# A change to a kernel

A Trainium2 kernel in raw Bass. Each change is traced through the code before it is run; then its result is given, and at the end why.

## The inputs

From the reference program:

~~~python
kernel_name = 'mk_xattn_ffn_d2_seqx_r4_84d180'
~~~

The reference program's inputs, by name, type and shape:

~~~text
x: float32 [2, 1024, 256]
ctx_1024: float32 [2, 154, 256]
mask_Bx1xSxS2_ik1: int32 [2, 1, 1024, 154]
L0_xattn_Wq: float32 [256, 256]
L0_xattn_Wk: float32 [256, 256]
L0_xattn_Wv: float32 [256, 256]
L0_ffn_w1: float32 [1024, 256]
L0_ffn_b1: float32 [1024]
L0_ffn_w2: float32 [256, 1024]
L0_ffn_b2: float32 [256]
L1_xattn_wq: float32 [256, 256]
L1_xattn_wk: float32 [256, 256]
L1_xattn_wv: float32 [256, 256]
L1_xattn_wo: float32 [256, 256]
L1_xattn_bq: float32 [256]
L1_xattn_bk: float32 [256]
L1_xattn_bv: float32 [256]
L1_xattn_bo: float32 [256]
L1_ffn_w1: float32 [1024, 256]
L1_ffn_b1: float32 [1024]
L1_ffn_w2: float32 [256, 1024]
L1_ffn_b2: float32 [256]
~~~

## The kernel

This version passes the check below. Parts that the changes do not touch are left out, as marked.

~~~python
from contextlib import ExitStack
import concourse.bass as bass
from concourse import mybir
ALU = mybir.AluOpType
ACT = mybir.ActivationFunctionType
AX_X = mybir.AxisListType.X
F32 = mybir.dt.float32
F32R = mybir.dt.float32r
BF16 = mybir.dt.bfloat16
F16 = mybir.dt.float16
F8 = mybir.dt.float8e4
I16 = mybir.dt.int16
# ... lines 13 to 15 left out
B, S, D = 2, 1024, 256
# ... lines 17 to 19 left out
H, HD = 16, 16
F = 1024
DC = D // P
FC = F // P
TB = 512
NBLK = B * S // TB
BPB = S // TB
TPB = TB // P
TPS = S // P
NT = B * S // P
HG = 4
QD = P // HG
NG = H // HG
GF = HG * HD
NQ = H * HD // P
UNITS = 10
DVE_INT = ((0, 1, 2), (0, 4), (0, 4), ())
LN_EPS = 1e-5
Q_EPS = 1e-8
RN = 1.5 * 2.0 ** 23
SHIFT = 17.0
CAP = 1.1128637547917594e36
def layers_kernel(nc, x, ctxT, maskT, ident, groupsel, wq0, wk0T, wv0T, w1_0, b1_0, w2_0, b2_0,
                  wq1T, wk1T, wv1T, wo1T, bq1, bk1, bv1, bo1, w1_1T, b1_1, w2_1T, b2_1, out):
    with ExitStack() as ctx:
# ... lines 45 to 51 left out
        def sem(name):
            return ctx.enter_context(nc.semaphore(name))
        def ring(engine, name, n=1):
            s = sem(name)
            credits[engine].append((s, n))
            credit_of[name] = n
            return s
        def done(s, n):
            return n + credit_of.get(s.name, 0)
# ... lines 61 to 84 left out
        hid = big[:].rearrange("p (m t) -> p m t", m=FC)
        exps = big[:, 0:10240].rearrange("p (u h t) -> p u h t", u=UNITS, h=2)
# ... lines 87 to 114 left out
        probs = r3[:, 2048:3328].rearrange("p (t n) -> p t n", n=KA + QD)
# ... lines 116 to 119 left out
        hqi = [a.bitcast(I16).rearrange("p (m t) -> p m t", m=FC) for a in (r4[:], r2[:, 2048:4096])]
        qT = r4[:].rearrange("p (b g t) -> p b g t", b=2, g=NQ)
        w1qT = r4[:, 0:1024].bitcast(BF16).rearrange("p (c f) -> p c f", c=DC)
        w2qT = sb("w2qT", [P, FC, D], BF16)
        xnTh = rounded_view("xnTh", [P, DC, TB])
        xnT = sb("xnT", [P, DC, TB])
        xnTl = sb("xnTl", [P, DC, TB], F32R)
# ... lines 127 to 133 left out
        sw2, rw2 = sb("sw2", [P, DC]), sb("rw2", [P, DC])
        s2c, bqc = sb("s2c", [P, DC]), sb("bqc", [P, DC])
# ... lines 136 to 138 left out
        sc = sb("sc", [P, 8])
        s1w, r1w, b1i = sb("s1w", [P, FC]), sb("r1w", [P, FC]), sb("b1i", [P, FC])
        hmx, hm8 = sb("hmx", [P, FC, 3]), sb("hm8", [P, FC])
        sc2 = sb("sc2", [P, FC])
# ... lines 143 to 148 left out
        bq1c, bk1c = sb("bq1c", [P, NQ]), sb("bk1c", [P, NQ])
        bv1c, bo1row, bosum = sb("bv1c", [P, DC]), sb("bo1row", [P, D]), sb("bosum", [P, D])
        bks = sb("bks", [P, NG])
        ctxr = sb("ctxr", [P, B, DC, QD])
        kz = sb("kz", [P, B, NG, KA + QD])
        vhead = sb("vhead", [P, B, H, QD])
        vpack = sb("vpack", [P, B, NG, QD])
        mask = sb("mask", [P, 2, B * S], U8)
        rden = sb("rden", [P, TPB, H])
        bo2 = sb("bo2", [2 * QD, D], F32R)
# ... lines 159 to 163 left out
        d_k0, d_q0, d_v0, d_f0, d_mask, d_l1, d_w2e, d_f1, stored = (
            sem(n) for n in ("d_k0", "d_q0", "d_v0", "d_f0", "d_mask", "d_l1", "d_w2e", "d_f1", "stored"))
        d_x = [sem(f"d_x{blk}") for blk in range(NBLK)]
        passed = sem("passed")
        raw_zero, pool_const, dve_const = sem("raw_zero"), sem("pool_const"), sem("dve_const")
        warm_ok, g_cent = sem("warm_ok"), sem("g_cent")
        p_k, p_v, p_g, p_ke, p_ve, p_ge = (sem("p_" + n) for n in ("k", "v", "g", "ke", "ve", "ge"))
        w_abs, w_s, w_sc, w_rn, w_q, w_T, w_ev = (
            sem("w_" + n) for n in ("abs", "s", "sc", "rn", "q", "T", "ev"))
        k_zero, k_sel, k_col, k_ctxr, k_mm, kz_act, kz_dve, v_mm, v_bias, v_ev, m_ok, e_w2, e_b2, e_hi, e_lo, wq_hi, wq_lo = (
            sem(n) for n in ("k_zero", "k_sel", "k_col", "k_ctxr", "k_mm", "kz_act", "kz_dve", "v_mm", "v_bias", "v_ev", "m_ok", "e_w2", "e_b2",
                             "e_hi", "e_lo", "wq_hi", "wq_lo"))
        class Norm:
            def __init__(self, n, copier):
                self.stats, self.mv = ring("dve", f"ln{n}_stats"), ring("dve", f"ln{n}_mv")
                self.nmean = ring("pool", f"ln{n}_nmean")
                self.var, self.rstd, self.nmr, self.xn = (sem(f"ln{n}_{s}") for s in ("var", "rstd", "nmr", "xn"))
                self.T = ring("pe", f"ln{n}_T", TPB)
                self.xnT = ring(copier, f"ln{n}_xnT", 2)
                self.xnTl = ring("dve", f"ln{n}_xnTl", 2)
        LN = [Norm(n, "act") for n in range(4)]
        a_rmax, a_nmax, a_rinv, a_scaled, a_pad = (sem("a_" + n) for n in ("rmax", "nmax", "rinv", "scaled", "pad"))
        a_T, a_xT, a_alpha, a_prob, a_PT, a_RT, a_rT, a_mT, a_VR, a_AV, a_x1 = (
            sem("a_" + n) for n in ("T", "xT", "alpha", "prob", "PT", "RT", "rT", "mT", "VR", "AV", "x1"))
        s_chain, s_col, g_T, s_max, g_bc, s_cols, s_in_ok, s_hid_ok = (
            sem(n) for n in ("s_chain", "s_col", "g_T", "s_max", "g_bc", "s_cols", "s_in_ok", "s_hid_ok"))
# ... lines 190 to 196 stand in the diff
                                        (("qk", UNITS), ("pv", 4), ("OT", 2), ("aT", 2), ("op", 2)))
        t_exp, t_oT, t_aTe = ring("act", "t_exp", 2), ring("act", "t_oT", 2), sem("t_aTe")
        t_msk, t_rden = sem("t_msk"), sem("t_rden")
        t_attn, t_x3 = ring("dve", "t_attn", 1), ring("dve", "t_x3", 1)
        f_mm, f_h8 = ring("pe", "f_mm", 1), ring("act", "f_h8", 4)
        f_out = ring("pe", "f_out", 2 * TPB)
        f_y16, f_y = ring("dve", "f_y16", 2), ring("dve", "f_y", TPB)
        def held(eng):
            eng.sem_inc(passed, 1)
        def once(w, k):
            return w[:, k, :].rearrange("p (g r f) -> p g r f", r=2, f=GF)[:, :, 0, :]
        def head_of(g, t):
            return 2 * HG * (g // 2) + 2 * t + g % 2
        def rest_exps(blk):
            return exps if blk % 2 else rest_even
        def cols2(i):
            return slice(2 * P * i, 2 * P * (i + 1))
        def turn_bank(i, blk):
            return 4 + 2 * i if blk else 2 + i
        def query_bank(g, blk):
            return 6 + g if blk else 2 + g
        def slot_of(g, t):
            return t ^ g
        def pack_of(g, s):
# ... lines 221 to 225 left out
        def converted(blk, half, by_dve):
            return sum((m in DVE_INT[b]) == by_dve for b in range(blk + 1) for m in range(FC)
# ... lines 228 to 230 left out
        def tiles(blk, j=0, n=1):
# ... lines 232 to 236 left out
        def norm_block_stats(dve, ln, blk):
# ... lines 238 to 246 left out
            nc.vector.tensor_scalar(ve[:, tiles(blk, 0, TPB)], mv[:, :, 1], LN_EPS, None, ALU.add).then_inc(ln.var, 1)
        def norm_rstd(pool, ln, blk):
            sl = tiles(blk, 0, TPB)
            pool.wait_ge(ln.mv, done(ln.mv, TPB * blk + TPB))
            nc.gpsimd.tensor_tensor(nmean[:, sl], mv[:, :, 0], minus[:], ALU.mult).then_inc(ln.nmean, 1)
# ... lines 252 to 255 left out
            nc.gpsimd.tensor_tensor(nmr[:, sl], nmean[:, sl], rstd[:, sl], ALU.mult).then_inc(ln.nmr, 1)
        def norm_apply(act, ln, src, t, j):
            act.wait_ge(ln.T, done(ln.T, t + 1 - TPB))
            nc.scalar.activation(stage[:, j, :], src[:, bass.ds(t, 1), :], ACT.Identity, bias=nmr[:, bass.ds(t, 1)],
                                 scale=rstd[:, bass.ds(t, 1)]).then_inc(ln.xn, 1)
# ... lines 261 to 272 left out
        def _(sp):
# ... lines 274 to 276 left out
            def load_x(blk):
                sp.dma_start(x_sb[:, TPB * blk:TPB * (blk + 1), :],
                             x[TB * blk:TB * (blk + 1), :].rearrange("(t p) d -> p t d", p=P)).then_inc(d_x[blk], 16)
# ... lines 280 to 311 left out
            for j in range(HG):
                sp.dma_start(mraw[QD * j:QD * j + KR, 1, :], maskT[KA:NK, :]).then_inc(d_mask, 16)
# ... lines 314 to 323 left out
        def _(pe):
# ... lines 325 to 329 left out
            for _ in range(7):
                mm(bank(7, TB), warm_t[:, 0:P], warm_t, start=True, stop=True)
# ... lines 332 to 355 left out
            def packed_values_projection(b):
                if b == 0:
                    pe.wait_ge(k_ctxr, B)
                for k in range(DC):
                    for j in range(TPB):
                        last = mm(ps[QD * j:QD * (j + 1), 7, D * b:D * (b + 1)], ctxr[:, b, k, :], wv0_sb[:, k, :],
                                  start=(k == 0), stop=(k == DC - 1), skip_group_check=True, tile_position=(0, QD * j))
# ... lines 363 to 382 left out
            def rest_turn(b):
                pe.wait_ge(a_xT, min(2 * b + 4, NT // 2))
                for j in range(TPB):
                    last = mm(ps[QD * j:QD * (j + 1), 0, 0:P], probs[:, TPB * (b % 2) + j, KA:KA + QD], idf[:], start=True,
                              stop=True, skip_group_check=True, tile_position=(0, QD * j))
                last.then_inc(a_RT, 1)
            def rest_values0(b):
# ... lines 390 to 394 left out
                for j in range(TPB):
                    row = slice(QD * j, QD * (j + 1))
# ... lines 397 to 470 left out
            def rest_values_projection(b):
                for a in range(2):
                    for k in range(DC):
                        for s in range(HG):
                            pair = [8 * a + 2 * (s ^ (2 * a + (n ^ (s % 2)))) + (n ^ (s % 2)) for n in range(2)]
                            at = 256 + 64 * b + 32 * a
                            last = mm(ps[QD * s:QD * (s + 1), 6, at:at + 32].rearrange("p (n d) -> p n d", d=HD),
# ... lines 478 to 481 left out
                                      tile_position=(0, QD * s))
# ... lines 483 to 487 left out
            def spread_max(n, at):
                pe.wait_ge(s_col, n)
                nc.tensor.transpose(ps[0:1, at, 0:P], sc[:, 0:1], idf[:]).then_inc(g_T, 1)
                pe.wait_ge(s_max, n)
                mm(ps[:, at, P:P + 1], ones_sb[0:1, :], sc[0:1, 1:2], start=True, stop=True).then_inc(g_bc, 1)
# ... lines 493 to 518 left out
            def first(pair, ms):
                for m in ms:
                    u = FC * pair + m
                    if u == 4:
                        pe.wait_ge(v_ev, 4)
                        pe.wait_ge(q_bo, 3)
# ... lines 525 to 528 left out
                    for h in range(2):
                        t = TB * (2 * pair + h)
                        for k in range(DC):
                            last = mm(bank(hidden_bank(u) + h, TB), w1qT[:, k, m * P:(m + 1) * P], xqT[:, k, t:t + TB],
# ... lines 533 to 555 left out
            def warm(n):
                for _ in range(n):
                    mm(bank(7, TB), idb[:], w2qT[:, 0:2, :].rearrange("p m d -> p (m d)"), start=True, stop=True)
# ... lines 559 to 564 left out
            pe.wait_ge(s_hid_ok, 1)
            def second(blk, half):
                if half == 0 and blk > 1:
                    pe.wait_ge(c_x2, blk - 1)
                pe.wait_ge(c_hq, done(c_hq, 2 * blk + half + 1))
                for m in range(FC // 2 * half, FC // 2 * (half + 1)):
                    for c in range(DC):
                        last = mm(bank(out_banks(blk) + c, TB), w2qT[:, m, c * P:(c + 1) * P], hq[:, blk % 2, m, :],
                                  start=(m == 0), stop=(m == FC - 1))
                        if m == FC - 1:
                            last.then_inc(c_mm, 1)
# ... lines 576 to 582 left out
            def queries(g, blk):
# ... lines 584 to 588 left out
                for n, (w, r, k) in enumerate(terms):
                    last = mm(bank(query_bank(g, blk), TB), w[:, k, g * P:(g + 1) * P], r[:, k, :],
                              start=(n == 0), stop=(n == len(terms) - 1))
                last.then_inc(q_mm, 1)
            def rest_scores(b, blk):
                for g in range(NG):
                    if g % 2 == 0:
                        pe.wait_ge(t_exp, done(t_exp, UNITS * (blk - 1) + UNITS - 1 + g // 2))
                        pe.wait_ge(q_ok, NQ * blk + (g // 2 + 1 if blk else NQ))
                    for t in range(HG):
                        row, s = slice(QD * t, QD * (t + 1)), slot_of(g, t)
                        last = mm(ps[QD * s:QD * (s + 1), g, :], kz[row, b, g, KA:KA + QD], qT[row, blk % 2, g // 2, :],
                                  start=True, stop=True, skip_group_check=True, tile_position=(QD * t, QD * s))
                    if g % 2:
                        last.then_inc(t_qk, 1)
            def scores(g, b, blk):
                pe.wait_ge(t_exp, done(t_exp, UNITS * blk + 2 * g + 2))
                for j in range(HG):
                    row = slice(QD * j, QD * (j + 1))
                    m = mm(bank(j, TB), kz[row, b, g, 0:KA], qT[row, blk % 2, g // 2, :], start=True, stop=True)
                    if j % 2:
                        m.then_inc(t_qk, 1)
            def rest_values(blk):
                b = blk // BPB
                for g in range(NG):
                    if g == 2:
                        pe.wait_ge(q_ok, NQ * min(blk + 2, NBLK))
                    for t in range(HG):
                        s = slot_of(g, t)
                        row = slice(QD * s, QD * (s + 1))
                        last = mm(ps[QD * t:QD * (t + 1), 4 + g, :], vpack[row, b, pack_of(g, s), :],
                                  rest_exps(blk)[row, g // 2, g % 2, :], start=(g > 1), stop=(g < 2),
                                  skip_group_check=True, tile_position=(QD * s, QD * t))
                    if g == 1:
                        last.then_inc(t_pv, 1)
            def values(half, blk):
                b = blk // BPB
                pe.wait_ge(t_msk, UNITS * blk + 6 + 4 * half)
                if half == 0:
                    pe.wait_ge(t_x3, done(t_x3, 2 * blk))
                    pe.wait_ge(t_aTe, 2 * blk)
                    if blk == 0:
                        pe.wait_ge(c_x2, NBLK)
                for g in (2 * half, 2 * half + 1):
                    for j in range(HG):
                        last = mm(ps[QD * j:QD * (j + 1), 4 + g, :], vhead[:, b, head_of(g, j), :],
                                  exps[:, 2 + 2 * g + j // 2, j % 2, :], start=(half == 0), stop=(half == 1),
                                  skip_group_check=True, tile_position=(0, QD * j))
# ... lines 637 to 652 left out
            def out_bias(i, blk):
                pe.wait_ge(q_bo, 4)
                pe.wait_ge(t_attn, done(t_attn, 2 * blk + i + 1))
                mm(ps[:, 5 + 2 * i, :], ones_sb[0:2 * QD, :].bitcast(F32R),
                   bo2[:].unsqueeze(1).broadcast_to((2 * QD, 2, D)), start=True, stop=False, skip_group_check=True)
# ... lines 658 to 669 left out
            def turn(i, blk):
                if blk == 0:
                    pe.wait_ge(s_hid_ok, 1)
                elif blk == 1:
                    pe.wait_ge(c_x2, NBLK - 1 + i)
                else:
                    pe.wait_ge(t_aTe, 2 * (blk - 2) + i + 1)
                for jj in range(2):
                    j = 2 * i + jj
                    pe.wait_ge(LN[2].xn, TPB * blk + j + 1)
                    for c in range(DC):
                        at = P * (2 * c + jj)
                        last = nc.tensor.transpose(ps[:, turn_bank(i, blk), at:at + P],
                                                   stage[:, j, c * P:(c + 1) * P], idf[:])
                    last.then_inc(LN[2].T, 1)
            def attention(blk):
                b, last = blk // BPB, blk == NBLK - 1
                rest_scores(b, blk)
                values(1, blk - 1)
                out_turn(0, blk - 1)
                scores(0, b, blk)
                attn_turn(0, blk - 1)
                out_turn(1, blk - 1)
                out_bias(0, blk - 1)
                out_part(0, 0, blk - 1)
                scores(1, b, blk)
                attn_turn(1, blk - 1)
                if not last:
                    turn(0, blk + 1)
                out_bias(1, blk - 1)
                out_part(1, 0, blk - 1)
                scores(2, b, blk)
                if not last:
                    turn(1, blk + 1)
                out_part(0, 1, blk - 1)
                out_part(1, 1, blk - 1)
                if not last:
                    queries(0, blk + 1)
                scores(3, b, blk)
                if not last:
                    queries(1, blk + 1)
                values(0, blk)
# ... lines 712 to 719 stand in the diff
            turn(0, 0)
            turn(1, 0)
            second(2, 1)
            pe.wait_ge(wq_lo, DC)
            queries(0, 0)
            queries(1, 0)
            back(2)
            rest_scores(0, 0)
# ... lines 728 to 736 stand in the diff
            queries(1, 1)
            scores(3, 0, 0)
            values(0, 0)
            rest_values(0)
            for blk in range(1, NBLK):
                attention(blk)
            def turn3(j, blk):
                norm_turn(pe, LN[3], TPB * blk + j, j)
            def hidden(m, blk):
                pe.wait_ge(f_h8, done(f_h8, FC * blk + m + 1 - 4))
                if blk == 0 and m == 2:
                    pe.wait_ge(t_aTe, 2 * NBLK)
                if blk == 0 and m == 3:
                    pe.wait_ge(t_x3, done(t_x3, 2 * NBLK))
                if m == 0:
                    pe.wait_ge(LN[3].xnTl, done(LN[3].xnTl, TPB * blk + TPB))
                terms = [(w, r, k) for w, r in ((w1eh, 0), (w1eh, 1), (w1el, 0)) for k in range(DC)]
                for n, (w, r, k) in enumerate(terms):
                    last = mm(bank(2 + m % 4, TB), w[:, k, m * P:(m + 1) * P], xn3T[:, r, k, bass.ds(TB * blk, TB)],
                              start=(n == 0), stop=(n == len(terms) - 1))
                last.then_inc(f_mm, 1)
            def output(blk):
                pe.wait_ge(f_h8, done(f_h8, FC * blk + FC))
                for j in range(TPB):
# ... lines 761 to 768 left out
            pe.wait_ge(t_exp, done(t_exp, UNITS * NBLK))
# ... lines 770 to 788 left out
        def _(act):
# ... lines 790 to 797 left out
            def prob(p):
# ... lines 799 to 803 left out
                for t in (2 * p, 2 * p + 1):
                    nc.scalar.activation(probs[:, t % (2 * TPB), 0:NK], ps[:, 1 + p % 2, NK * (t % 2):NK * (t % 2 + 1)],
                                         ACT.Exp, bias=nbias[:, t:t + 1], scale=rstd[:, t:t + 1],
# ... lines 807 to 848 left out
            for u in range(2):
                nc.scalar.activation(bks[:, u::2], bk1c[:], ACT.Copy, scale=hsel[:, u:u + 1]).then_inc(k_col, 1)
            act.wait_ge(k_col, 6)
            act.wait_ge(k_mm, 1)
            for g in range(2):
                nc.scalar.activation(kz[:, :, g, 0:NK], ps[:, 1, 0:B * NK].rearrange("p (b n) -> p b n", b=B),
                                     ACT.Identity, bias=bks[:, g:g + 1], scale=hsel[:, g:g + 1]).then_inc(kz_act, 1)
# ... lines 856 to 859 left out
            nc.scalar.activation(w2e8[:], w2e, ACT.Copy, saturate=False).then_inc(e_w2, 1)
            def input_int(t):
                nc.scalar.activation(xi[:, t, :], x_sb[:, t, :], ACT.Identity, bias=qshift[:, t:t + 1],
                                     scale=qscale[:, t:t + 1]).then_inc(b_ia, 1)
            act.wait_ge(s_in_ok, 1)
# ... lines 865 to 870 left out
            for pair in range(NBLK // 2):
                for h in range(2):
                    blk = 2 * pair + h
                    act.wait_ge(b_T, blk + 1)
                    nc.scalar.copy(xqT[:, :, TB * blk:TB * (blk + 1)],
                                   ps[:, 5 * h, :].bitcast(BF16).rearrange("p (c t) -> p c t", c=DC)).then_inc(b_xqT, 1)
                if pair == 0:
                    act.wait_ge(w_q, 4)
                    for t in range(2 * TPB, NT):
                        input_int(t)
                    quantised_input(2)
                    quantised_input(3)
                    act.wait_ge(k_zero, 6)
                    for b in range(B):
                        act.wait_ge(v_mm, b + 1)
                        nc.scalar.copy(vhead[:, b, :, 0:HD], ps[:, 6 + b, 0:D].rearrange("p (h d) -> p h d", d=HD)
                                       ).then_inc(v_ev, 1)
                    for b in range(B):
                        act.wait_ge(v_mm, B + b + 1)
                        nc.scalar.copy(vpack[:, b, :, 0:HD], ps[:, 6, D + GF * b:D + GF * (b + 1)].rearrange(
                            "p (n d) -> p n d", d=HD)).then_inc(v_ev, 1)
                    act.wait_ge(v_bias, 1)
                    act.wait_ge(q_bo, 1)
                    nc.scalar.copy(bo2[0:1, :], ps[0:1, 7, D:2 * D]).then_inc(q_bo, 1)
                    nc.scalar.copy(bosum[0:1, :], ps[0:1, 7, D:2 * D]).then_inc(q_bo, 1)
            act.wait_ge(w_T, 2)
            nc.scalar.copy(w2qT[:, 0:FC // 2, :].rearrange("p m d -> p (m d)"), ps[:, 0, :].bitcast(BF16)).then_inc(w_ev, 1)
            act.wait_ge(w_T, 3)
# ... lines 899 to 911 stand in the diff
                    act.wait_ge(c_hq, done(c_hq, 2 * (NBLK - 1)))
                nc.scalar.activation(qT[:, blk % 2, g, :], ps[:, query_bank(g, blk), :], ACT.Identity,
                                     bias=bq1c[:, g:g + 1]).then_inc(q_ok, 1)
            def apply(j, blk):
                if j == 0:
                    act.wait_ge(LN[2].nmr, blk + 1)
                norm_apply(act, LN[2], x_sb, TPB * blk + j, j)
            def xn_hi(i, blk):
                act.wait_ge(LN[2].T, done(LN[2].T, TPB * blk + 2 * i + 2))
                act.wait_ge(q_mm, done(q_mm, NQ * blk))
                nc.scalar.copy(xnTh[:, :, cols2(i)], turned_pair(i, blk)).then_inc(LN[2].xnT, 1)
            def exp(u, blk):
                act.wait_ge(t_qk, done(t_qk, UNITS * blk + u + 1))
                if u < 2:
                    act.wait_ge(t_pv, done(t_pv, 2 * (blk - 1)))
                else:
                    act.wait_ge(t_pv, done(t_pv, 2 * (blk - 1) + 1 + (u >= 6)))
                es = rest_exps(blk) if u < 2 else exps
                nc.scalar.activation(es[:, u], ps[:, 2 * (u % 2):2 * (u % 2) + 2, :], ACT.Exp, scale=HD ** -0.5,
                                     bias=shift_c[:]).then_inc(t_exp, 1)
            def group_copy(half, blk):
                act.wait_ge(t_pv, done(t_pv, 2 * blk + half + 1))
                act.wait_ge(t_OT, done(t_OT, 2 * (blk - 1) + half + 1))
                nc.scalar.copy(oT[:, 2 * half:2 * half + 2, :], ps[:, 4 + 2 * half:6 + 2 * half, :]).then_inc(t_oT, 1)
# ... lines 936 to 939 left out
            def attention(blk):
                last = blk == NBLK - 1
                exp(0, blk)
                exp(1, blk)
                group_copy(1, blk - 1)
                if not last:
                    apply(0, blk + 1)
                exp(2, blk)
                out_copy(0, blk - 1)
                exp(3, blk)
                if not last:
                    apply(1, blk + 1)
                    apply(2, blk + 1)
                exp(4, blk)
                out_copy(1, blk - 1)
                exp(5, blk)
                if not last:
                    apply(3, blk + 1)
                    xn_hi(0, blk + 1)
                exp(6, blk)
                if not last:
                    xn_hi(1, blk + 1)
                exp(7, blk)
                if not last:
                    query_copy(0, blk + 1)
                exp(8, blk)
                if not last:
# ... lines 967 to 989 stand in the diff
            query_copy(0, 1)
            query_copy(1, 1)
            exp(8, 0)
            exp(9, 0)
            group_copy(0, 0)
            for blk in range(1, NBLK):
                attention(blk)
            def apply3(blk):
                act.wait_ge(LN[3].nmr, blk + 1)
                for j in range(TPB):
                    norm_apply(act, LN[3], x3, TPB * blk + j, j)
            def xn3_hi(j, blk):
                act.wait_ge(LN[3].T, done(LN[3].T, TPB * blk + j + 1))
                nc.scalar.copy(xn3T[:, 0, :, bass.ds(P * (TPB * blk + j), P)], turned(j)).then_inc(LN[3].xnT, 1)
            def relu(m, blk):
                act.wait_ge(f_mm, done(f_mm, FC * blk + m + 1))
                act.wait_ge(f_out, done(f_out, TPB * (blk - 1)))
                held(act)
                nc.scalar.activation(h8[:, blk % 2, m, :], ps[:, 2 + m % 4, :], ACT.Relu,
                                     bias=b1e[:, m:m + 1], saturate=False).then_inc(f_h8, 1)
            act.wait_ge(LN[2].T, done(LN[2].T, NT))
            act.wait_ge(d_f1, 48)
            apply3(0)
# ... lines 1013 to 1027 left out
        def _(pool):
# ... lines 1029 to 1034 left out
            nc.gpsimd.memset(probs[:, :, NK:KA + QD], 0.0).then_inc(a_pad, 1)
# ... lines 1036 to 1045 left out
            def scaled_probs(p):
                pool.wait_ge(a_rinv, p + 1)
                for t in (2 * p, 2 * p + 1):
                    pr = probs[:, t % (2 * TPB), 0:NK]
                    nc.gpsimd.tensor_scalar(pr, pr, rinv[:, t:t + 1], None, ALU.mult).then_inc(a_scaled, 1)
            def rounded_weights(w, r, ms):
                for m in ms:
                    nc.gpsimd.tensor_scalar(w[:, m, :], w[:, m, :], r[:, m:m + 1], RN, ALU.mult, ALU.add).then_inc(w_rn, 1)
            def quantised_weights(q, w, n):
                q, w = (a.rearrange("p a b -> p (a b)") for a in (q, w))
                for i in n:
                    nc.gpsimd.tensor_scalar(q[:, TB * i:TB * (i + 1)], w[:, TB * i:TB * (i + 1)], 1.0, -RN, ALU.mult,
                                            ALU.add).then_inc(w_q, 1)
            rstd0(0)
            rstd0(1)
            nc.gpsimd.memset(bo2[:].bitcast(F32), 0.0).then_inc(q_bo, 1)
            nc.gpsimd.memset(vhead[:], 0.0).then_inc(k_zero, 1)
            nc.gpsimd.memset(vpack[:], 0.0).then_inc(k_zero, 1)
            nc.gpsimd.memset(kz[:, :, :, NK:KA + QD], 0.0).then_inc(k_zero, 1)
# ... lines 1065 to 1073 left out
            pool.wait_ge(w_sc, 1)
            rounded_weights(w1raw, rw1, range(4))
            scaled_probs(4)
            rounded_weights(w1raw, rw1, range(4, FC))
            scaled_probs(5)
            norm_rstd(pool, LN[1], 0)
            pool.wait_ge(w_rn, FC)
            quantised_weights(w1q, w1raw, (0, 1))
            scaled_probs(6)
            quantised_weights(w1q, w1raw, (2, 3))
            scaled_probs(7)
            norm_rstd(pool, LN[1], 1)
            pool.wait_ge(w_sc, 2)
            rounded_weights(w2raw, rw2, range(DC))
            norm_rstd(pool, LN[1], 2)
            pool.wait_ge(w_rn, FC + DC)
            quantised_weights(w2q, w2raw, (0, 1))
            norm_rstd(pool, LN[1], 3)
            quantised_weights(w2q, w2raw, (2, 3))
            pool.wait_ge(d_l1, 240)
            for k in range(DC):
                nc.gpsimd.tensor_copy(wqh[:, k, :].rearrange("p (g f) -> p g f", f=GF), once(wq1_sb, k)).then_inc(wq_hi, 1)
            for k in range(DC):
                pool.wait_ge(wq_hi, k + 1)
# ... lines 1098 to 1104 stand in the diff
            pool.wait_ge(d_f1, 48)
            nc.gpsimd.tensor_copy(w1eh[:], w1e_sb[:]).then_inc(e_hi, 1)
            norm_rstd(pool, LN[3], 0)
            norm_rstd(pool, LN[3], 1)
            norm_rstd(pool, LN[3], 2)
            norm_rstd(pool, LN[3], 3)
        @block.vector
        def _(dve):
            chain = [0]
            def link(ins):
                chain[0] += 1
                ins.then_inc(s_chain, 1)
                dve.wait_ge(s_chain, chain[0])
            give_credits(dve, "dve")
            nc.vector.memset(ones_sb[:], 1.0).then_inc(dve_const, 1)
            def norm_stats0(blk):
                dve.wait_ge(d_x[blk], 16)
                for j in range(TPB):
                    norm_tile_stats(dve, LN[0], x_sb, TPB * blk + j, j)
                norm_block_stats(dve, LN[0], blk)
            dve.wait_ge(d_q0, 32)
            link(nc.vector.tensor_reduce(wmean[:], wq0_sb, AX_X, ALU.add))
            link(nc.vector.tensor_scalar(wmean[:], wmean[:], -1.0 / D, None, ALU.mult))
            for k in range(DC):
                ins = nc.vector.tensor_scalar(wq0_sb[:, k, :], wq0_sb[:, k, :], wmean[:, k:k + 1], None, ALU.add)
# ... lines 1130 to 1134 left out
            nc.vector.tensor_tensor(hsel[:], gsel[:, 0:2], gsel[:, 2:4], ALU.add).then_inc(k_sel, 1)
            def neg_max(p):
# ... lines 1137 to 1142 left out
                nc.vector.tensor_tensor(nbias[:, pair], nmax[:, pair], rstd[:, pair], ALU.mult).then_inc(a_nmax, 1)
# ... lines 1144 to 1147 left out
            def add(t):
                dve.wait_ge(a_AV, t + 1)
                nc.vector.tensor_tensor_reduce(out=x_sb[:, t, :], in0=ps[:, 4 + t % TPB, 0:D], in1=x_sb[:, t, :], scale=1.0,
                                               scalar=-3.0e38, op0=ALU.add, op1=ALU.max, accum_out=rowmax[:, t:t + 1]
# ... lines 1152 to 1160 left out
            def weight_scale(i, sw, rw):
                dve.wait_ge(w_abs, 2 * i + 2)
                nc.vector.tensor_scalar(sw[:], sw[:], Q_EPS, 1.0 / 127.0, ALU.max, ALU.mult).then_inc(w_s, 1)
# ... lines 1164 to 1180 left out
            add(0)
            add(1)
# ... lines 1183 to 1185 left out
            weight_max(w2raw, sw2, 0)
            sum_inverse(4)
            add(2)
            add(3)
# ... lines 1190 to 1193 left out
            add(4)
            add(5)
# ... lines 1196 to 1198 left out
            weight_max(w2raw, sw2, 1)
            weight_scale(1, sw2, rw2)
            sum_inverse(6)
            add(6)
            add(7)
# ... lines 1204 to 1207 left out
            for t in range(8, NT):
                add(t)
                stats1(t)
            def spread_max(n, at, s):
                dve.wait_ge(g_T, n)
                nc.vector.tensor_reduce(sc[0:1, 1:2], ps[0:1, at, 0:P], AX_X, ALU.max).then_inc(s_max, 1)
                dve.wait_ge(g_bc, n)
                link(nc.vector.tensor_scalar(sc[:, s:s + 1], ps[:, at, P:P + 1], Q_EPS, 1.0 / 255.0, ALU.max, ALU.mult))
                link(nc.vector.reciprocal(sc[:, s + 1:s + 2], sc[:, s:s + 1]))
            dve.wait_ge(k_sel, 1)
            dve.wait_ge(k_col, 2)
            dve.wait_ge(k_mm, NQ)
            for u in range(2):
                nc.vector.tensor_scalar(kz[:, :, 2 + u, 0:NK], ps[:, 2, 0:B * NK].rearrange("p (b n) -> p b n", b=B),
                                        bk1c[:, 1:2], hsel[:, u:u + 1], ALU.add, ALU.mult).then_inc(kz_dve, 1)
# ... lines 1223 to 1226 left out
            link(nc.vector.tensor_tensor(xmax[:], rowmax[:], rstd[:], ALU.mult))
            link(nc.vector.tensor_tensor(xmax[:], xmax[:], nmr[:], ALU.add))
            nc.vector.tensor_reduce(sc[:, 0:1], xmax[:], AX_X, ALU.max).then_inc(s_col, 1)
            dve.wait_ge(w_sc, 2)
            spread_max(1, 2, 2)
            nc.vector.tensor_scalar(qscale[:], rstd[:], sc[:, 3:4], None, ALU.mult).then_inc(s_cols, 1)
            nc.vector.tensor_scalar(qshift[:], nmr[:], sc[:, 3:4], None, ALU.mult).then_inc(s_in_ok, 1)
            def input_int(t):
                nc.vector.tensor_scalar(xi[:, t, :], x_sb[:, t, :], qscale[:, t:t + 1], qshift[:, t:t + 1], ALU.mult,
                                        ALU.add).then_inc(b_iv, 1)
# ... lines 1237 to 1242 left out
            dve.wait_ge(s_in_ok, 1)
# ... lines 1244 to 1250 left out
            link(nc.vector.tensor_scalar(s1w[:], sw1[:], sc[:, 2:3], None, ALU.mult))
            link(nc.vector.reciprocal(r1w[:], s1w[:]))
            link(nc.vector.tensor_tensor(b1i[:], b1c[:], r1w[:], ALU.mult))
            link(nc.vector.tensor_scalar(b1i[:], b1i[:], RN, None, ALU.add))
            link(nc.vector.tensor_scalar(b1i[:], b1i[:], -RN, None, ALU.add))
            link(nc.vector.memset(hmx[:, :, 2], -1.0e38))
# ... lines 1257 to 1259 left out
            link(nc.vector.tensor_tensor(bqc[:], b2c[:], rw2[:], ALU.mult))
# ... lines 1261 to 1263 left out
            def hidden_max(u, h=0, n=2):
# ... lines 1265 to 1268 left out
                nc.vector.tensor_scalar(
                    hid[:, m, TB * (2 * pair + h):TB * (2 * pair + h + n)],
                    ps[:, hidden_bank(u) + h:hidden_bank(u) + h + n, :].rearrange("p h t -> p (h t)"), b1i[:, m:m + 1],
                    -1.0e38, ALU.add, ALU.max, accum_out=hmx[:, m, pair + h:pair + h + 1]).then_inc(b_h, 1)
# ... lines 1273 to 1277 left out
            link(nc.vector.tensor_reduce(hm8[:], hmx[:], AX_X, ALU.max))
            link(nc.vector.tensor_tensor(hm8[:], hm8[:], s1w[:], ALU.mult))
            nc.vector.tensor_reduce(sc[:, 0:1], hm8[:], AX_X, ALU.max).then_inc(s_col, 1)
            spread_max(2, 0, 4)
            nc.vector.tensor_scalar(sc2[:], s1w[:], sc[:, 5:6], None, ALU.mult).then_inc(s_hid_ok, 1)
            dve.wait_ge(w_T, 3)
            dve.wait_ge(s_hid_ok, 1)
            dve.wait_ge(LN[1].nmr, NBLK)
            def hidden_int(blk, m):
                if blk > 1:
                    dve.wait_ge(c_hq, done(c_hq, 2 * (blk - 2) + 2 * m // FC + 1))
                nc.vector.tensor_scalar(hqi[blk % 2][:, m, :], hid[:, m, TB * blk:TB * (blk + 1)], sc2[:, m:m + 1], None,
                                        ALU.mult).then_inc(c_rnd, 1)
            def quantised(blk, half):
                dve.wait_ge(c_rnd, converted(blk, half, True))
                dve.wait_ge(c_rn, converted(blk, half, False))
                dve.wait_ge(c_mm, done(c_mm, DC * (blk - 1)))
                ms = slice(FC // 2 * half, FC // 2 * (half + 1))
                nc.vector.tensor_scalar(hq[:, blk % 2, ms, :], hqi[blk % 2][:, ms, :], 0.0, None, ALU.max
                                        ).then_inc(c_hq, 1)
            def scaled(blk):
                if blk > 1:
                    dve.wait_ge(c_back, blk - 1)
                for c in range(DC):
                    dve.wait_ge(c_mm, done(c_mm, DC * blk + c + 1))
                    nc.vector.tensor_scalar(yT[:, blk % 2, c, :], ps[:, out_banks(blk) + c, :], bqc[:, c:c + 1],
                                            s2c[:, c:c + 1], ALU.add, ALU.mult).then_inc(c_y, 1)
            def added(blk):
                dve.wait_ge(c_back, blk + 1)
                xb = x_sb[:, tiles(blk, 0, TPB), :]
                nc.vector.tensor_tensor(xb, xb, ps[:, out_banks(blk):out_banks(blk) + DC, :].rearrange("p b (j d) -> p (b j) d", d=D), ALU.add
                                        ).then_inc(c_x2, 1)
            def stats2(blk):
                dve.wait_ge(c_x2, blk + 1)
                for j in range(TPB):
                    norm_tile_stats(dve, LN[2], x_sb, TPB * blk + j, j)
                norm_block_stats(dve, LN[2], blk)
            def xn_lo(i, blk):
                dve.wait_ge(LN[2].xnT, done(LN[2].xnT, 2 * blk + i + 1))
                nc.vector.tensor_tensor(xnTl[:, :, cols2(i)], turned_pair(i, blk), xnTh[:, :, cols2(i)].bitcast(F32),
                                        ALU.subtract).then_inc(LN[2].xnTl, 1)
            def masked(u, blk):
                es = rest_exps(blk) if u < 2 else exps
                dve.wait_ge(t_exp, done(t_exp, UNITS * blk + u + 1))
                nc.vector.scalar_tensor_tensor(
                    out=es[:, u], in0=es[:, u], scalar=CAP,
                    in1=mask[:, 1 if u < 2 else 0, TB * blk:TB * (blk + 1)].unsqueeze(1).broadcast_to((P, 2, TB)),
                    op0=ALU.min, op1=ALU.mult).then_inc(t_msk, 1)
            def norm_den(half, blk):
                hs = slice(H // 2 * half, H // 2 * (half + 1))
                o = ps[:, 4 + 2 * half:6 + 2 * half, :].rearrange("p b (j h q) -> p (b j) h q", j=2, q=QD)
# ... lines 1329 to 1332 left out
                nc.vector.tensor_tensor(attn[:, :, P * half:P * (half + 1)].rearrange("p j (h d) -> p j h d", d=HD),
                                        o[:, :, :, 0:HD],
                                        rden[:, :, hs].unsqueeze(3).broadcast_to((P, TPB, H // 2, HD)), ALU.mult
                                        ).then_inc(t_attn, 1)
            def residual(i, blk):
                dve.wait_ge(t_op, done(t_op, 2 * blk + i + 1))
                nc.vector.tensor_tensor(x3[:, tiles(blk, 2 * i, 2), :], x_sb[:, tiles(blk, 2 * i, 2), :],
                                        ps[:, 5 + 2 * i, :].rearrange("p (j d) -> p j d", j=2), ALU.add
# ... lines 1341 to 1346 left out
            def attention(blk):
                last = blk == NBLK - 1
                masked(0, blk)
                norm_den(0, blk - 1)
                masked(1, blk)
                norm_den(1, blk - 1)
                masked(2, blk)
                masked(3, blk)
                if last:
                    dve.wait_ge(e_hi, 1)
                    for k in range(DC):
                        nc.vector.tensor_tensor(w1el[:, k, :], w1e_sb[:, k, :], w1eh[:, k, :].bitcast(F32), ALU.subtract
                                                ).then_inc(e_lo, 1)
                masked(4, blk)
                masked(5, blk)
                if not last:
                    xn_lo(0, blk + 1)
                    xn_lo(1, blk + 1)
                masked(6, blk)
                residual(0, blk - 1)
                residual(1, blk - 1)
                masked(7, blk)
                masked(8, blk)
                masked(9, blk)
                dve.wait_ge(LN[2].nmr, NBLK)
                for j in range(TPB):
                    stats(j, blk - 1)
            for m in range(3):
# ... lines 1375 to 1418 stand in the diff
                t = TPB * blk + j
                dve.wait_ge(LN[3].xnT, done(LN[3].xnT, t + 1))
                nc.vector.tensor_tensor(xn3T[:, 1, :, bass.ds(P * t, P)], turned(j),
                                        xn3T[:, 0, :, bass.ds(P * t, P)].bitcast(F32), ALU.subtract
                                        ).then_inc(LN[3].xnTl, 1)
            def result(blk):
                for j in range(TPB + 1):
                    if j < TPB:
                        t = TPB * blk + j
                        dve.wait_ge(f_out, done(f_out, t + 1))
                        dve.wait_ge(f_y, done(f_y, t + 1 - TPB))
                        nc.vector.tensor_tensor(y16[:, j, :], ps[:, 6 + j % 2, 0:D], b2e16, ALU.add).then_inc(f_y16, 1)
                    if j:
                        dve.wait_ge(f_y16, done(f_y16, TPB * blk + j))
                        nc.vector.tensor_tensor(x3[:, tiles(blk, j - 1), :], x3[:, tiles(blk, j - 1), :],
                                                y16[:, j - 1, :].unsqueeze(1), ALU.add).then_inc(f_y, 1)
            for step, j in ((xn3_lo, 0), (xn3_lo, 1), (norm_den, 0), (norm_den, 1), (xn3_lo, 2), (xn3_lo, 3), (residual, 0),
                            (residual, 1)):
                step(j, 0 if step is xn3_lo else NBLK - 1)
            for j in range(TPB):
                xn3_lo(j, 1)
            for j in range(TPB):
                stats(j, NBLK - 1)
            dve.wait_ge(d_f1, 48)
# ... lines 1443 to 1485 left out
~~~

## The check

Each version is built for the chip and then run in the instruction-level simulator with its race detector on. The run must end, and the outputs must be finite and agree with the reference within bounds. A version can fail by a data race, a semaphore race, a deadlock, NaN or inf, wrong values, a read of memory that it has not written, or a refusal by the build. The simulator fills memory that was never written with NaN and refuses most reads of bytes that still belong to an earlier tile.

## Change 1, to the kernel above

~~~diff
--- before.py
+++ after.py
@@ -190,7 +190,7 @@
         b_ia, b_iv, b_T, b_xq, b_xqa, b_xqT = (sem("b_ia"), sem("b_iv"), sem("b_T"), sem("b_xq"), sem("b_xqa"),
                                                ring("act", "b_xqT", 2))
         b_mm, b_h = sem("b_mm"), sem("b_h")
-        c_rn, c_rnd, c_hq, c_x2 = sem("c_rn"), sem("c_rnd"), ring("dve", "c_hq", 4), sem("c_x2")
+        c_s2, c_rn, c_rnd, c_hq, c_x2 = sem("c_s2"), sem("c_rn"), sem("c_rnd"), ring("dve", "c_hq", 4), sem("c_x2")
         c_mm, c_y, c_back = ring("pe", "c_mm", 2 * DC), sem("c_y"), sem("c_back")
         q_mm, q_ok, q_bo = ring("pe", "q_mm"), sem("q_ok"), sem("q_bo")
         t_qk, t_pv, t_OT, t_aT, t_op = (ring("pe", "t_" + n, c) for n, c in
@@ -712,8 +712,8 @@
                 rest_values(blk)
             second(0, 0)
             second(0, 1)
+            second(1, 0)
             back(0)
-            second(1, 0)
             second(1, 1)
             second(2, 0)
             back(1)
@@ -728,9 +728,9 @@
             second(3, 0)
             scores(0, 0, 0)
             second(3, 1)
-            turn(0, 1)
             scores(1, 0, 0)
             back(3)
+            turn(0, 1)
             turn(1, 1)
             scores(2, 0, 0)
             queries(0, 1)
@@ -899,13 +899,11 @@
             nc.scalar.copy(w2qT[:, FC // 2:FC, :].rearrange("p m d -> p (m d)"), ps[:, 5, :].bitcast(BF16)).then_inc(w_ev, 1)
             act.wait_ge(s_hid_ok, 1)
             act.wait_ge(w_T, 3)
-            for blk in range(NBLK):
-                for m in range(FC):
-                    if m % (FC // 2) == 0:
-                        act.wait_ge(c_hq, done(c_hq, 2 * (blk - 2) + 2 * m // FC + 1))
-                    if m not in DVE_INT[blk]:
-                        nc.scalar.activation(hqi[blk % 2][:, m, :], hid[:, m, TB * blk:TB * (blk + 1)], ACT.Copy,
-                                             scale=sc2[:, m:m + 1]).then_inc(c_rn, 1)
+            def hidden_int(blk, m):
+                if blk > 1:
+                    act.wait_ge(c_hq, done(c_hq, 2 * (blk - 2) + 2 * m // FC + 1))
+                nc.scalar.activation(hqi[blk % 2][:, m, :], hid[:, m, TB * blk:TB * (blk + 1)], ACT.Copy,
+                                     scale=sc2[:, m:m + 1]).then_inc(c_rn, 1)
             def query_copy(g, blk):
                 act.wait_ge(q_mm, done(q_mm, NQ * blk + g + 1))
                 if blk == 0:
@@ -967,23 +965,33 @@
                     query_copy(1, blk + 1)
                 exp(9, blk)
                 group_copy(0, blk)
+            for blk in range(NBLK - 1):
+                for m in range(FC):
+                    if m not in DVE_INT[blk]:
+                        hidden_int(blk, m)
+            hidden_int(3, 0)
+            hidden_int(3, 1)
             for j in range(TPB):
                 apply(j, 0)
             for i in range(2):
                 xn_hi(i, 0)
-            for g in range(NQ):
-                query_copy(g, 0)
+            for m in range(2, 6):
+                hidden_int(3, m)
+            query_copy(0, 0)
+            hidden_int(3, 6)
+            query_copy(1, 0)
+            hidden_int(3, 7)
             exp(0, 0)
             exp(1, 0)
             apply(0, 1)
             apply(1, 1)
             exp(2, 0)
             exp(3, 0)
-            xn_hi(0, 1)
             apply(2, 1)
             apply(3, 1)
             exp(4, 0)
             exp(5, 0)
+            xn_hi(0, 1)
             xn_hi(1, 1)
             exp(6, 0)
             exp(7, 0)
@@ -1098,7 +1106,11 @@
                 nc.gpsimd.tensor_tensor(
                     wql[:, k, :].rearrange("p (g f) -> p g f", f=GF), once(wq1_sb, k),
                     wqh[:, k, :].bitcast(F32).rearrange("p (g f) -> p g f", f=GF), ALU.subtract).then_inc(wq_lo, 1)
-            pool.wait_ge(s_in_ok, 1)
+            pool.wait_ge(s_hid_ok, 1)
+            nc.gpsimd.tensor_scalar(s2c[:], sw2[:], sc[:, 4:5], None, ALU.mult).then_inc(c_s2, 1)
+            nc.gpsimd.tensor_scalar(bqc[:], bqc[:], sc[:, 5:6], RN, ALU.mult, ALU.add).then_inc(c_s2, 1)
+            pool.wait_ge(c_s2, 2)
+            nc.gpsimd.tensor_scalar(bqc[:], bqc[:], -RN, None, ALU.add).then_inc(c_s2, 1)
             for blk in range(NBLK):
                 norm_rstd(pool, LN[2], blk)
             pool.wait_ge(c_x2, NBLK)
@@ -1375,44 +1387,38 @@
                 hidden_int(0, m)
             quantised(0, 0)
             hidden_int(1, 0)
+            quantised(0, 1)
             hidden_int(1, 4)
-            quantised(0, 1)
             hidden_int(2, 0)
             hidden_int(2, 4)
-            link(nc.vector.tensor_scalar(s2c[:], sw2[:], sc[:, 4:5], None, ALU.mult))
-            link(nc.vector.tensor_scalar(bqc[:], bqc[:], sc[:, 5:6], RN, ALU.mult, ALU.add))
-            link(nc.vector.tensor_scalar(bqc[:], bqc[:], -RN, None, ALU.add))
             quantised(1, 0)
+            dve.wait_ge(c_s2, 3)
+            scaled(0)
             quantised(1, 1)
-            scaled(0)
-            quantised(2, 0)
             added(0)
             stats2(0)
+            quantised(2, 0)
             scaled(1)
             quantised(2, 1)
             added(1)
             xn_lo(0, 0)
             xn_lo(1, 0)
-            quantised(3, 0)
             scaled(2)
             stats2(1)
+            quantised(3, 0)
             quantised(3, 1)
             added(2)
-            stats2(2)
             masked(0, 0)
             masked(1, 0)
+            stats2(2)
             scaled(3)
+            masked(2, 0)
+            added(3)
             xn_lo(0, 1)
-            added(3)
-            masked(2, 0)
-            masked(3, 0)
             xn_lo(1, 1)
-            for u in range(4, UNITS):
+            for u in range(3, UNITS):
                 masked(u, 0)
             stats2(3)
-            dve.wait_ge(q_bo, 3)
-            nc.vector.tensor_tensor(bo2[QD:QD + 1, :], bosum[0:1, :], bo2[0:1, :].bitcast(F32), ALU.subtract
-                                    ).then_inc(q_bo, 1)
             for blk in range(1, NBLK):
                 attention(blk)
             def xn3_lo(j, blk):
~~~

### Trace

1. Hunks in order.
 - Semaphores: `c_s2` is added; `c_rn`, `c_rnd`, `c_hq` and `c_x2` stay.
 - PE: `second(1, 0)` moves ahead of `back(0)` (out banks, `c_mm`, `c_back`).
 - PE: `turn(0, 1)` (bank 4) moves behind `scores(1, 0, 0)` and `back(3)`.
 - ACT: the integer loop becomes `hidden_int(blk, m)`, which writes `hqi` and increments `c_rn`.
 - ACT: block 3's eight conversions are spread among `apply`, `xn_hi` and `query_copy`; `xn_hi(0, 1)` moves behind `exp(5, 0)`.
 - Pool: it now waits `s_hid_ok`, then computes `s2c` and `bqc` with `c_s2`.
 - DVE: the `s2c`/`bqc` links leave, `wait_ge(c_s2, 3)` enters, and `quantised`, `scaled`, `added`, `stats2`, `xn_lo` and `masked` are reordered.
 - DVE: the last removal takes out `dve.wait_ge(q_bo, 3)` and the subtract into `bo2[QD:QD + 1, :]` with its `then_inc(q_bo, 1)`.

2. `c_s2`. Pool writes `s2c` (+1) and `bqc` (+1), waits 2, then writes `bqc` again (+1), total 3. Are its inputs complete? `sc[:, 4:5]` and `sc[:, 5:6]` are written by `link(...)` in `spread_max(2, 0, 4)`, and `bqc` by an earlier `link`. Each of these is waited on by DVE before the instruction that increments `s_hid_ok`, and Pool waits for that. All operands are in SBUF, so the GpSimd ban on PSUM is respected. `scaled(0)` follows `dve.wait_ge(c_s2, 3)`. The read of `bqc` written by the preceding Pool instruction has a semaphore wait, too. This handover is ordered.

3. DVE order at the head. `hidden_int(2, 4)` waits for two quantised halves; `quantised(0, 0)` and `quantised(0, 1)` are both ahead of it. `quantised(1, 0)` needs ACT's block 1 conversions, and ACT's loop over blocks 0 to 2 has no wait on anything later: its block 2 needs halves 1 and 2 only. PE's `second(1, 0)` needs three halves, and `quantised(1, 0)` is before `scaled(0)`, so moving `back(0)` behind it closes no cycle. `second(0, ...)` needs halves 1 and 2, present. `out_banks` and `back` are left out, so their bank numbers are not checked here.

4. Middle blocks. `quantised(2, 0)` now follows `stats2(0)`; `added(0)` wants `c_back` 1, from `back(0)`, which wants `scaled(0)`, earlier on DVE. PE's `second(2, 0)` wants `c_x2` 1 and five halves, both supplied before DVE stops at `scaled(1)`; that one needs `second(1, 1)`, already issued. `back(1)` then supplies `added(1)`.

5. ACT block 3. `hidden_int(3, 0)` wants three halves and `hidden_int(3, 4)` four, both before `scaled(1)`. Does `apply(0, 0)` stall? It wants `LN[2].nmr` 1, from Pool after `stats2(0)`; present. `xn_hi(0, 0)` wants `turn(0, 0)`, which PE issues after `back(1)`. `hidden_int(3, 2)` and `(3, 3)` follow, and `quantised(3, 0)` gets its inputs.

6. Between them, `query_copy(0, 0)` waits for `done(c_hq, 6)`, the sixth half being `quantised(2, 1)`, ahead on DVE. That is also what protects `qT`, which lies over `r4`, the `hqi[0]` buffer; block 3 uses `hqi[1]` in `r2`. `queries(0, 0)` wants the low parts from `xn_lo(0, 0)` and `xn_lo(1, 0)`, issued before `scaled(2)`. `hidden_int(3, 6)` and `(3, 7)` therefore complete, and `quantised(3, 1)` with them.

7. `turn(0, 1)`. PE issues `scores(1, 0, 0)`, which wants four exps. ACT runs `exp(2, 0)` and `exp(3, 0)` after `apply(1, 1)`, which needs `stats2(1)`, present. `back(3)` wants `scaled(3)`; before it DVE has `masked(0, 0)`, `masked(1, 0)` and `stats2(2)`, whose needs are met. `turn(0, 1)` waits `c_x2` 3 (`added(2)`), and `turn(1, 1)` waits 4 (`added(3)`, fed by `back(3)`). ACT's `xn_hi(0, 1)` comes after `exp(5, 0)`, which needs only `scores(1, 0, 0)`. `xn_lo(0, 1)` and `xn_lo(1, 1)` precede `masked(3, 0)`; the first `values` needs `t_msk` 6 and comes later on PE. Block 0 runs through.

8. Now `q_bo`, whose last producer is removed. Increments in the print:
 - Pool: `memset(bo2[:].bitcast(F32), 0.0).then_inc(q_bo, 1)` gives 1.
 - ACT: after `act.wait_ge(q_bo, 1)`, the copies into `bo2[0:1, :]` and `bosum[0:1, :]` give 2 and 3.
 - DVE: the subtract gave 4, and it is gone. No added line restores it.
 Waits: PE in `first` has `pe.wait_ge(q_bo, 3)`, which is met. `out_bias` has `pe.wait_ge(q_bo, 4)`.

9. Could an unseen line raise `q_bo` to 4? The omitted stretches cannot be read, but the printed protocol argues against it: the removed DVE code waited for 3 to know that both ACT copies had landed, and PE's waits of 3 and 4 separate those copies from the subtract. A further increment that could land ahead of the subtract's would spoil those thresholds. `q_bo` is made by `sem(...)`, not `ring(...)`, so it has no starting credit.

10. Following it. `attention(1)` on PE runs `rest_scores(0, 1)`, `values(1, 0)`, `out_turn(0, 0)`, `scores(0, 0, 1)`, `attn_turn(0, 0)`, `out_turn(1, 0)`, then `out_bias(0, 0)`. There the value is 3 and the wait wants 4. PE never reaches `out_part(0, 0, 0)`, so `t_op` never rises. DVE stops in `residual(0, 0)`, and ACT stops for later scores. Had PE gone on, the low half of the output bias would also be missing from row `QD` of `bo2`, a smaller matter that is never reached.

11. Weighing. The reordered work and the Pool handover close on printed waits; the bank maps in omitted lines leave a small chance of an earlier conflict. The missing fourth increment is certain on every schedule. The forecast is a hang with PE waiting at `out_bias(0, 0)` for `q_bo` to reach 4.

Verdict before the run: it deadlocks (chance of passing: 3 in 100).

### Result

The version deadlocked.

~~~text
DeadlockException: Deadlock detected!
simulate(): machine quiescent with 17 timeline(s) still parked — deadlock:
  core 0 I-2070: parked on SemWait { wait: SyncWait { sync_type: semaphore, id: 232, ant_name: Some("t_qk"), wait_mode: sem_ge_imm, wait_value: Some(25), wait_reg: None }, receive_overhead_ns: 4 }
  core 0 I-2566: parked on SemWait { wait: SyncWait { sync_type: semaphore, id: 180, ant_name: Some("ln3_mv"), wait_mode: sem_ge_imm, wait_value: Some(5), wait_reg: None }, receive_overhead_ns: 35 }
  core 0 I-3223: parked on SemWait { wait: SyncWait { sync_type: semaphore, id: 237, ant_name: Some("t_exp"), wait_mode: sem_ge_imm, wait_value: Some(17), wait_reg: None }, receive_overhead_ns: 7 }
[cut]
~~~

## Trying a fix

Step 8 names it: `q_bo` ends at 3. ACT's `t_qk` 25 is `exp(4, 1)`; DVE's `t_exp` 17 is `masked(4, 1)`, ahead of step 10's `residual(0, 0)`; Pool's `ln3_mv` 5 is `norm_rstd` for block 0. PE's line is cut.

~~~diff
--- before.py
+++ after.py
@@ -1420,4 +1420,7 @@
                 masked(u, 0)
             stats2(3)
+            dve.wait_ge(q_bo, 3)
+            nc.vector.tensor_tensor(bo2[QD:QD + 1, :], bosum[0:1, :], bo2[0:1, :].bitcast(F32), ALU.subtract
+                                    ).then_inc(q_bo, 1)
             for blk in range(1, NBLK):
                 attention(blk)
~~~

The restored subtract fills row `QD` of `bo2` and raises `q_bo` to 4, so `out_bias(0, 0)` passes. Its wait for 3 is met by earlier Pool and ACT work, so it closes no cycle, and it stands before `attention(1)`. The rest of the reordering stays. The remaining risk is a bank conflict or wrong value in blocks 1 to 3 that the hang hid; block 0 already ran through, so a pass is likely. Chance of passing: 91 in 100.

The patched version passed the check.

The pass confirms that the removed subtract, with its wait and the fourth `q_bo` increment, was all that the check missed; no chip ran the patched version. The patch cures the fault and gives up only the removal of the subtract; the rest of the change stays. The forecast's "block 0 already ran through" is false: its `out_bias(0, 0)` and `residual(0, 0)` had not run. No run tested the other hunks singly.

## Why change 1 failed

The rule comes from the code: a wait for at least a count never passes when all the increments that can reach the semaphore fall short of it. Before the change, DVE's subtract supplied the last one, after its own wait for both ACT copies, so PE's wait in `out_bias` also meant that the low bias row was written. A chip would be expected to hang too (not run); the Trainium skill's page on debugging hangs lists unsatisfiable semaphore waits as a cause.

The trace in hindsight. The forecast was right, and by the real cause; steps 8 and 9 decided it.

Step 10 has a false place: "DVE stops in `residual(0, 0)`". In `attention(1)` DVE meets `masked(4, 1)` first and stops there. "ACT stops for later scores" is right. Step 7's "Block 0 runs through" holds on PE only as far as `out_turn(1, 0)`: PE never gets past block 0's `out_bias(0, 0)`, which stands in `attention(1)`.

Step 9 rested on inference about left-out lines. The hang, and the pass of the patched version once the subtract and its increment were back, bear it out. The bank doubts of steps 3 and 11 are settled for the simulator by the same pass. The low bias half that step 10 calls missing is written again in the patched version.

To carry over. When a change removes an instruction that increments a semaphore, recount that semaphore's remaining increments against every wait that remains. An instruction that was dropped and not moved does no harm only if no remaining wait needs its increment and no remaining read needs its result.
